# A change to a kernel

A Trainium2 kernel in raw Bass. Each change is traced through the code before it is run; then its result is given, and at the end why.

## The inputs

The reference program's inputs, by name, type and shape:

~~~text
L0_attn_a_hidden_states: float32 [2, 512, 512]
L0_attn_a_q_codes: int32 [512, 4096]
L0_attn_a_q_scales: float32 [4, 4096]
L0_attn_a_k_codes: int32 [512, 1024]
L0_attn_a_k_scales: float32 [4, 1024]
L0_attn_a_v_codes: int32 [512, 1024]
L0_attn_a_v_scales: float32 [4, 1024]
L0_attn_a_o_codes: int32 [4096, 512]
L0_attn_a_o_scales: float32 [32, 512]
L0_attn_b_Wq: float32 [512, 512]
L0_attn_b_Wk: float32 [512, 128]
L0_attn_b_Wv: float32 [512, 128]
L0_attn_b_Wo: float32 [512, 512]
L0_ffn_gate_w: float32 [8, 512]
L0_ffn_lora_A: float32 [8, 64, 512]
L0_ffn_lora_B: float32 [8, 512, 64]
~~~

## The kernel

This version passes the check below. Parts that the changes do not touch are left out, as marked.

~~~python
from contextlib import ExitStack
import numpy as np
import concourse.bass as bass
from concourse import mybir
F32 = mybir.dt.float32
F16 = mybir.dt.float16
BF16 = mybir.dt.bfloat16
I32 = mybir.dt.int32
U32 = mybir.dt.uint32
ALU = mybir.AluOpType
ACT = mybir.ActivationFunctionType
AX = mybir.AxisListType.X
P = 128
B, S, D = 2, 512, 512
TOK = B * S
NT = TOK // P
ST = S // P
KT = D // P
EPS = 1e-5
A_HEADS, KV_HEADS, A_HD = 32, 8, 128
# ... lines 21 to 24 left out
EXPERTS, RANK, TOP_K = 8, 64, 2
# ... lines 26 to 66 left out
HALF = NT // 2
GATE_BANK = [(7, 4), (5, 7)]
MT_BANK = [2, 0]
PEAK_BANK = 5
CTX_BANK = 5
SETS = 2 * KV_HEADS
B_STEPS = [(0, 0, 3), (0, 0, 2), (0, 0, 1), (0, 1, 3), (0, 1, 2), (0, 1, 1), (1, 0, 2), (1, 0, 3), (0, "max", 0),
           (1, 0, 1), (1, 1, 3)]
for _q in range(1, SETS):
    B_STEPS += [(_q, 1, 2)]
    B_STEPS += [(_q + 1, 0, 2), (_q + 1, 0, 3)] if _q + 1 < SETS else []
    B_STEPS += [(_q, 1, 1)]
    B_STEPS += [(_q + 1, 0, 1), (_q + 1, 1, 3)] if _q + 1 < SETS else []
# ... lines 80 to 86 left out
LOTS = (("lora_a", "gate", "lora_b"), ("b_q", "b_kv", "b_o"))
WEIGHTS = LOTS[0] + LOTS[1]
W_COLS = {"lora_a": KT * EXPERTS * RANK, "lora_b": KT * D, "b_q": KT * D, "b_kv": KT * 2 * KV_HEADS * B_HD,
          "b_o": KT * D, "gate": KT * EXPERTS}
# ... lines 91 to 102 left out
def ring_holder(kind, k, place):
    i = ring_place(kind, k) - 4
    while i >= -28:
        held, back = RING[i % 28], i < 0
        before = held[0] in ("cc", "oo")
        if place == "start":
            there = not back and held[0] == "n"
        elif place == "first":
            there = held[0] == "n" if back else not before
        elif place == "last":
            there = back or held[0] != "n"
        elif place == "tail":
# ... lines 115 to 121 left out
def build(nc, t_in, out):
    ctx = ExitStack()
    with ctx:
        def sb(name, shape, dt):
            return ctx.enter_context(nc.sbuf_tensor(name, shape, dt))
        def sem(name):
            return ctx.enter_context(nc.semaphore(name))
        banks = ctx.enter_context(nc.psum_tensor("bank", [P, 8, 512], F32))
        bank = [banks[:, i] for i in range(8)]
        x = sb("x", [P, NT, D], F32)
        xt = sb("xt", [P, 2, KT, TOK], F16)
        xt_hi, xt_lo = xt[:, 0], xt[:, 1]
        xn = sb("xn", [P, 2, D], F32)
        rows = sb("rows", [P, 2, 2, D], F16)
        ident = sb("ident", [P, P], F32)
# ... lines 137 to 142 left out
        iota_e = sb("iota_e", [P, EXPERTS], F32)
# ... lines 144 to 149 left out
        w_peaks = sb("w_peaks", [P, P], F32)
# ... lines 151 to 189 left out
        def sa(name, shape, dt):
            return a_ctx.enter_context(nc.sbuf_tensor(name, shape, dt))
        ocode = sa("ocode", [P, GROUP, D], I32)
        ocode_f = ocode[:].bitcast(F32)
        oscale = sa("oscale", [P, GROUP, D], F32)
# ... lines 195 to 206 left out
        wo_hi = sa("wo_hi", [P, 2, GROUP, D], F16)
        wo_lo = sa("wo_lo", [P, 2, GROUP, D], F16)
# ... lines 209 to 220 left out
        raw = {"lora_a": qcode_f.rearrange("p g n -> p (g n)"), "lora_b": qscale[:].rearrange("p g n -> p (g n)"),
               "gate": kvscale[:].rearrange("p i g n -> p (i g n)")[:, 0:W_COLS["gate"]],
# ... lines 223 to 230 left out
        ctx_b = sb("ctx_b", [P, NT, D], F32)
        hs = sb("hs", [P, 2, D], F32)
        mt_hi = sb("mt_hi", [P, 2, D], F16)
        mt_lo = sb("mt_lo", [P, 2, D], F16)
        lg = sb("lg", [P, NT, EXPERTS], F32)
# ... lines 236 to 243 left out
        chosen = sb("chosen", [P, NT, TOP_K, EXPERTS], F32)
        wfull = sb("wfull", [P, NT, EXPERTS], F32)
        hidden_ = ExitStack()
        hidden = hidden_.enter_context(nc.sbuf_tensor("hidden", [P, NT, EXPERTS * RANK], F32))
        hidden_.close()
        stage = ExitStack()
        def staged(name, shape, dt):
            return stage.enter_context(nc.sbuf_tensor(name, shape, dt))
        rq1 = staged("rq1", [P, 2, D], F32)
        rq2 = staged("rq2", [P, 2, D], F32)
# ... lines 254 to 273 left out
        d_raw, amaxw_done, redw, invw_done = ([sem(f"{n}{i}") for i in range(2)] for n in (
            "d_raw", "amaxw_done", "redw", "invw_done"))
# ... lines 276 to 291 left out
        d_turned, d_rows = ([sem(f"{n}{i}") for i in range(2)] for n in ("d_turned", "d_rows"))
        ctx_ps, ctxhi_done, ctx_done, o_ps, o_added = (sem(n) for n in (
            "ctx_ps", "ctxhi_done", "ctx_done", "o_ps", "o_added"))
        g_ps, dif_done, ex_done, gate_step, h_ps, h_done, hs_done, mt_ps, mthi_done, mt_done, y_ps, y_added = (
            sem(n) for n in ("g_ps", "dif_done", "ex_done", "gate_step", "h_ps", "h_done", "hs_done",
                             "mt_ps", "mthi_done", "mt_done", "y_ps", "y_added"))
# ... lines 298 to 302 left out
        d_sel, bs_ps, bs_read, bsplit, bsplit_done, bk_ps, bexp, brden, bctxt_ps, bctxt, bctx_ps, bctx = (
            sem(n) for n in ("d_sel", "bs_ps", "bs_read", "bsplit", "bsplit_done", "bk_ps", "bexp", "brden", "bctxt_ps",
                             "bctxt", "bctx_ps", "bctx"))
# ... lines 306 to 322 left out
        def rows_landed(c, t):
            return 16 * (HALF * (c // 2) + t // 2 + 1)
# ... lines 325 to 327 left out
        def _(sp):
            x_in = t_in["x"].rearrange("b s d -> (b s) d").rearrange("(t p) d -> p t d", p=P)
            sp.dma_start(scn, t_in["scales"]).then_inc(d_scale, 16)
            sp.dma_start(ident[:], t_in["ident"]).then_inc(d_ident, 16)
# ... lines 332 to 352 left out
            def turn_rows(c, t):
                sp.wait_ge(xt_done, NT * c + t + 1)
                sp.dma_start_transpose(xt[:, :, :, t * P:(t + 1) * P].rearrange("p i k n -> p (i k) n"),
                                       rows[:, t % 2].rearrange("p i n -> p (i n)")).then_inc(d_rows[t % 2], 16)
# ... lines 357 to 369 left out
            for t in range(NT):
                sp.wait_ge(y_added, NT + B * ST + t + 1)
# ... lines 372 to 374 left out
        def _(pool):
# ... lines 376 to 378 left out
            pool.iota(iota_e[:], pattern=[[1, EXPERTS]], base=0, channel_multiplier=0,
# ... lines 380 to 510 left out
            def largest():
                pool.wait_ge(amaxw_done[0], 3)
                pool.partition_all_reduce(pow_w[:, 0:3], amax_w[:, 0:3], P, bass.bass_isa.ReduceOp.max
                                          ).then_inc(redw[0], 1)
# ... lines 515 to 522 left out
            w_low("lora_a", 0, 4)
            ln_rsqrt(1, 2)
            w_low("lora_a", 1, 4)
            w_low("lora_a", 2, 4)
            w_low("lora_a", 3, 4)
            w_low("gate", 0, 1)
# ... lines 529 to 534 left out
            def weighted(ph):
                for t in range(NT):
                    if t % HALF == 0:
                        pool.wait_ge(wfull_done, 2 * ph + t // HALF + 1)
                    pool.wait_ge(h_done, NT * ph + t + 1)
                    if t >= 2:
                        pool.wait_ge(mt_ps, 2 * NT * ph + t - 1)
                    pool.tensor_tensor(hs[:, t % 2].rearrange("p (e r) -> p e r", e=EXPERTS),
                                       hidden[:, t].rearrange("p (e r) -> p e r", e=EXPERTS),
                                       wfull[:, t].unsqueeze(2).broadcast_to([P, EXPERTS, RANK]),
# ... lines 545 to 614 left out
            for q in range(SETS):
                if q + 1 < SETS:
# ... lines 617 to 625 left out
        def _(act):
            def ln_hi(c, t):
                act.wait_ge(xt_ps, NT * (c // 2) + t + 1)
                act.activation(xt_hi[:, :, t * P:(t + 1) * P],
                               bank[LN_BANK[c][t]][:].rearrange("p (k n) -> p k n", k=KT),
                               ACT.Copy, scale=X_UP).then_inc(xthi_done, 1)
            def row_hi(c, t):
                act.wait_ge(xn_ready, NT * c + t + 1)
                if c == 3 or t >= 2:
                    act.wait_ge(d_rows[t % 2], rows_landed(c, t) - 16)
                act.activation(rows[:, t % 2, 0], bank[XN_BANK[c][t % 2]][:], ACT.Copy, scale=X_UP).then_inc(xthi_done, 1)
# ... lines 637 to 656 left out
            def first_high(name):
# ... lines 658 to 667 left out
                act.activation(hi, w, ACT.Copy).then_inc(first_hi, 1)
# ... lines 669 to 693 left out
            def rope_hi(j, name):
# ... lines 695 to 697 left out
                act.activation((k_hi if kind == "k" else q_hi)[:, i], rt1[:, u % 2], ACT.Copy).then_inc(rothi_done, 1)
            def v_high(j, b):
                act.wait_ge(proj_ps, 12 * j + V_AT[b] + 1)
                act.activation(v_hi[:, b], bank[ring_bank("v", b)][:], ACT.Copy, scale=PROJ_DN
                               ).then_inc(vhi_done, 1)
            def a_exps(j, s):
                n = 8 * j + s
                act.wait_ge(smax_done, 4 * n + 4)
                act.activation(shift[:, s % 2], smax[:, s % 2], ACT.Copy, scale=c_score[:, 1:2]
# ... lines 707 to 712 left out
            def b_exps(q, which):
                home = GROUP * ((q + 1) % 2)
                if q == 1:
                    for i in range(2):
                        act.wait_ge(d_q[i], 16 * HALF)
                        act.wait_ge(d_k[i], 16 * HALF)
# ... lines 719 to 729 left out
            def b_ctx_out(quad):
                act.wait_ge(bctxt_ps, quad + 1)
                act.activation(ctx_t, bank[CTX_BANK][:], ACT.Copy).then_inc(bctxt, 1)
            def probs_high(j, s, first=False):
# ... lines 734 to 736 left out
                for i in PROB_ORDER:
                    c = A_ORDER.index(i)
                    act.activation(p_row[:, s % 2, HI_AT[i]:HI_AT[i] + P_STEP * i + 1:P_STEP], turned_back(i, s),
                                   ACT.Copy, scale=rden[:, s % 2, c:c + 1]).then_inc(phi_done, 1)
            def ctx_high(j, kind, s):
                act.wait_ge(ctx_ps, 8 * j + s + 1)
                act.activation(ctx_hi[:, s], bank[ring_bank(kind, s)][:], ACT.Copy, scale=1.0 / P_UP
# ... lines 744 to 808 left out
                rope_hi(j, ("q", 7))
                a_exps(j, 6)
                ctx_high(j, "c", 4)
                probs_high(j, 6)
                if not last:
                    rope_hi(j + 1, ("k", 0))
                    rope_hi(j + 1, ("q", 0))
                    codes(j, "o", ocode, ocode_f, d_code["o"], 16 * (j + 1) + 16, o_code)
                a_exps(j, 7)
                ctx_high(j, "c", 5)
                probs_high(j, 7)
                if not last:
                    rope_hi(j + 1, ("q", 1))
            act_norm(ST)
            rope_hi(0, ("k", 0))
            ln_hi(0, ST)
            rope_hi(0, ("q", 0))
            act_norm(ST + 1)
            codes(0, "o", ocode, ocode_f, d_code["o"], 16, o_code)
            rope_hi(0, ("q", 1))
            ln_hi(0, ST + 1)
            act_norm(ST + 2)
            group(0, True, False)
            with act.Fori(1, KV_HEADS - 1) as j:
                group(j, False, False)
            group(KV_HEADS - 1, False, True)
            def w_scale(n):
                i = WEIGHTS.index(n)
                act.wait_ge(invw_done[i // 3], 1)
                act.activation(raw[n], raw[n], ACT.Copy, scale=inv_w[:, i:i + 1]).then_inc(w_scaled, 1)
            def w_high(n):
                act.wait_ge(w_scaled, WEIGHTS.index(n) + 1)
                act.activation(w_hi[n][:], raw[n], ACT.Copy).then_inc(whi_done, 1)
            w_scale("lora_a")
            ctx_high(KV_HEADS - 1, "cc", 6)
            w_high("lora_a")
            w_scale("gate")
            w_high("gate")
            row_hi(1, 0)
            row_hi(1, 1)
            ctx_high(KV_HEADS - 1, "cc", 7)
            row_hi(1, 2)
            w_scale("lora_b")
            row_hi(1, 3)
            w_high("lora_b")
            row_hi(1, ST)
            beside = [(w, n) for n in LOTS[1] for w in (w_scale, w_high)]
            def m_high(m, src_scale):
                act.wait_ge(mt_ps, m + 1)
                act.activation(mt_hi[:, m % 2], bank[MT_BANK[m % 2]][:],
                               ACT.Copy, scale=src_scale).then_inc(mthi_done, 1)
            def gate_exp(ph, h):
                ts = slice(h * HALF, (h + 1) * HALF)
                act.wait_ge(dif_done, 2 * ph + h + 1)
# ... lines 863 to 869 stand in the diff
                for t in range(3):
                    h_out(ph, t)
                    row_hi(c, 5 + t)
                for t in range(3, NT - 1):
# ... lines 874 to 889 stand in the diff
                i2 = t % 2
                act.wait_ge(bk_mul, t + 1)
                act.activation(heads_v(bv, t), bank[6 + t % 2][:, P:2 * P].rearrange("p (h d) -> p h d", d=B_HD),
                               ACT.Copy, scale=PROJ_DN_B).then_inc(bv_done, 1)
                act.wait_ge(bq_rot, t + 1)
                if t >= 2:
                    act.wait_ge(d_q[t % 2], 16 * (t // 2))
                st = q_stack[:, i2].rearrange("p (h a e d) -> p h a e d", h=B_HEADS, a=2, e=2)
                rq = rq1[:, i2].rearrange("p (h d) -> p h d", d=B_HD).unsqueeze(2)
                act.activation(st[:, :, 0], rq.broadcast_to([P, B_HEADS, 2, B_HD]), ACT.Copy).then_inc(bq_hi, 1)
                act.wait_ge(bk_rot, t + 1)
                if t >= 2:
                    act.wait_ge(d_k[t % 2], 16 * (t // 2))
                st = k_stack[:, i2].rearrange("p (h e a d) -> p h e a d", h=KV_HEADS, e=4, a=2)
                rk = rk1[:, i2].rearrange("p (h d) -> p h d", d=B_HD).unsqueeze(2)
                act.activation(st[:, :, :, 0], rk.broadcast_to([P, KV_HEADS, 4, B_HD]), ACT.Copy).then_inc(bk_hi, 1)
            def stack_again(t):
                act.wait_ge(bq_once, t + 1)
                st = q_stack[:, t % 2].rearrange("p (h a e d) -> p h a e d", h=B_HEADS, a=2, e=2)
                act.activation(st[:, :, 1, 1], st[:, :, 1, 0], ACT.Copy).then_inc(bq_lo, 1)
            ln_hi(2, 0)
            ln_hi(2, 1)
            for t in range(NT):
                if t + 2 < NT:
                    ln_hi(2, t + 2)
                stack_high(t)
                stack_again(t)
            for q in range(SETS + 2):
                if q < SETS:
                    b_exps(q, range(LOADS - 1))
                if 1 <= q <= SETS:
                    b_ctx_out(q - 1)
                if q < SETS:
                    b_exps(q, range(LOADS - 1, LOADS))
            row_hi(3, 0)
# ... lines 925 to 934 stand in the diff
        def _(pe):
            def three(out_ap, a_hi, a_lo, b_hi, b_lo, k, n, stop=True):
                pe.matmul(out_ap, a_hi, b_hi, start=(k == 0), stop=False)
                pe.matmul(out_ap, a_hi, b_lo, start=False, stop=False)
                return pe.matmul(out_ap, a_lo, b_hi, start=False, stop=(stop and k == n - 1))
            def ln_t(c, t):
                pe.wait_ge(xn_ready, NT * c + t + 1)
                if t >= 2:
                    pe.wait_ge(xt_done, NT * c + t - (c > 0 or t != NT - 1))
                for k in range(KT):
                    mm = pe.transpose(bank[LN_BANK[c][t]][:, k * P:(k + 1) * P],
                                      xn[:, t % 2, k * P:(k + 1) * P], ident[:])
                mm.then_inc(xt_ps, 1)
            def keep_busy(k, n):
                for _ in range(n):
                    pe.matmul(bank[k][:, 0:S - P], mask_w[:, 0:P], mask_w[:, 0:S - P], start=True, stop=True)
            pe.wait_ge(d_ident, 16)
            pe.wait_ge(amaxq_done, 4)
            pe.transpose(bank[2][0:4, 0:P], amax_q[:], ident[:]).then_inc(redq, 1)
            pe.wait_ge(consts, 4)
            pe.wait_ge(top_done, 4)
            pe.matmul(bank[3][:, 0:4], ones_q[:], diag_q[:], start=True, stop=True).then_inc(redq, 1)
            pe.wait_ge(consts, 5)
            keep_busy(4, 12)
            for t in range(ST):
                ln_t(0, t)
                keep_busy(4, 2 if t < ST - 1 else 4)
            pe.wait_ge(xt_done, ST)
            def ring_wait(j, kind, k, place):
                held = ring_holder(kind, k, place)
                if held is None or place == "start" and (kind, k) == ("q", 1):
                    return
                name, i, back = held
                if name in ("c", "cc"):
                    pe.wait_ge(ctx_done, 8 * (j - back - (name == "cc")) + i + 1)
                elif name in ("o", "oo"):
                    pe.wait_ge(o_added, NT * (j - back - (name == "oo")) + i + 1)
                elif name == "n":
                    pe.wait_ge(proj_read, 12 * (j - back + 1) + PROJ_AT[i] + 1)
                else:
                    pe.wait_ge(proj_read, 12 * (j - back) + PROJ_AT[name, i] + 1)
            def project(j, kind, s, place):
                o_ap = bank[ring_bank(kind, s, place == "start")]
                ring_wait(-1 if place == "start" else j - ((kind, s) in AHEAD), kind, s, place)
                b = s if kind != "q" else s // GROUP
                cols = slice(b * S, (b + 1) * S)
                if (kind, s) == ("k", 0):
                    pe.wait_ge(kv_w, 2 * j + 1)
                if (kind, s) == ("v", 0):
                    pe.wait_ge(kv_w, 2 * j + 2)
                if kind == "q" and b == 0:
                    pe.wait_ge(q_w, 4 * j + s + 1)
                if (kind, s) == ("q", 3) and place == "first":
                    pe.wait_ge(proj_read, PROJ_AT["q", 1] + 1)
# ... lines 989 to 1156 left out
                scores(0, 5, True)
                project(0, "q", 7, "first")
                a_pv(0, "c", 3, 0, "first")
                project(1, "k", 0, "first")
                scores(0, 6, True)
                project(1, "q", 0, "first")
                a_pv(0, "c", 4, 0, "first")
                a_out(0, 0, "o", 0, 0, "first")
                a_out(0, 0, "o", 1, 0, "first")
                scores(0, 7, True)
                project(1, "q", 1, "first")
                a_pv(0, "c", 5, 0, "first")
                a_out(0, 0, "o", 2, 0, "first")
            project(0, "k", 0, "start")
            project(0, "q", 0, "start")
            project(0, "q", 1, "start")
            ln_t(0, ST)
            project(0, "q", 2, "first")
            ln_t(0, ST + 1)
            first_group()
            with pe.Fori(0, KV_HEADS // 2 - 1) as i:
                group(2 * i + 1, 1, "middle")
                group(2 * i + 2, 0, "middle")
            group(KV_HEADS - 1, 1, "last")
            tail()
            def turn(m, src, ready, count):
                pe.wait_ge(ready, count)
                if m >= 2:
                    pe.wait_ge(mt_done, m - 1)
                bk = bank[MT_BANK[m % 2]]
                for k in range(KT):
                    mm = pe.transpose(bk[:, k * P:(k + 1) * P], src[:, k * P:(k + 1) * P], ident[:])
                mm.then_inc(mt_ps, 1)
            def second(m, name):
                wh = w_hi[name][:].rearrange("p (k n) -> p k n", k=KT)
                wl = w_lo[name][:].rearrange("p (k n) -> p k n", k=KT)
                pe.wait_ge(mt_done, m + 1)
                if m >= 2:
                    pe.wait_ge(y_added, m - 1)
                for k in range(KT):
                    ks = slice(k * P, (k + 1) * P)
                    mm = three(bank[y_bank(m)][:], mt_hi[:, m % 2, ks], mt_lo[:, m % 2, ks], wh[:, k], wl[:, k], k, KT)
                mm.then_inc(y_ps, 1)
            def wide(out_ap, t, name, n, ks=range(KT)):
                wh = w_hi[name][:].rearrange("p (k n) -> p k n", k=KT)
                wl = w_lo[name][:].rearrange("p (k n) -> p k n", k=KT)
                ts = slice(t * P, (t + 1) * P)
                for k in ks:
                    mm = three(out_ap, xt_hi[:, k, ts], xt_lo[:, k, ts], wh[:, k], wl[:, k], k, KT)
                return mm
            def experts(ph):
                c = 1 + 2 * ph
                m0, f0 = ph * 2 * NT, ph * NT
# ... lines 1210 to 1216 stand in the diff
                    if t == NT - 3 and ph == 0:
                        pe.wait_ge(amaxw_done[1], 3)
                        pe.transpose(bank[PEAK_BANK][0:3, 0:P], amax_w[:, 3:6], ident[:]).then_inc(redw[1], 1)
                    if t == HALF:
                        if ph == 0:
                            pe.wait_ge(o_added, NT * KV_HEADS)
                        else:
# ... lines 1224 to 1237 stand in the diff
                pe.wait_ge(h_done, f0 + NT - 1)
                for t in range(NT):
                    if t + 1 < NT:
                        turn(m0 + t + 1, hs[:, (t + 1) % 2], hs_done, f0 + t + 2)
                    elif ph == 0:
                        pe.wait_ge(mt_done, NT - 1)
                        ln_t(2, 0)
                    second(m0 + t, "lora_b")
                if ph == 0:
                    ln_t(2, 1)
            experts(0)
            def b_mask(out_at):
                for n in range(2):
                    w = B_MASK_W + n * P
                    m = B_MASK + n * P // 2
                    for f in range(2):
                        rows = slice(f * P // 2, (f + 1) * P // 2)
                        mm = pe.matmul(out_at[f][:, n * P // 2:(n + 1) * P // 2], sel[rows, w:w + P],
                                       sel[rows, m:m + P // 2], start=False, stop=(n == 1))
                return mm
            def b_scores(q, c, i):
                j, b = set_place(q)
                at = STEP_AT[q, c, i]
                if j == 0 and (c, i) in ((0, 3), (0, 2)):
                    for i2 in range(2):
                        pe.wait_ge(d_q[i2], 16 * ST // 2 * (b + 1))
                        pe.wait_ge(d_k[i2], 16 * ST // 2 * (b + 1))
                if at >= 2:
                    pe.wait_ge(bs_read, at - 1)
                tiles = ((2, P), (0, 0)) if i == 2 else ((i, 0),)
                for ti, o in tiles:
                    for f in range(2):
                        rows = slice(f * P // 2, (f + 1) * P // 2)
                        pe.matmul(bank[step_bank(at) + f][:, o:o + (ti + 1) * P],
                                  qt_b[rows, 2 * j + c, b * S + ti * P:b * S + (ti + 1) * P],
                                  kt_b[rows, j, b * S:b * S + (ti + 1) * P], start=True, stop=False)
                    mm = b_mask([bank[step_bank(at) + f][:, o + ti * P:o + (ti + 1) * P] for f in range(2)])
                mm.then_inc(bs_ps, 1)
            def b_turn_max(q):
                at = STEP_AT[q, "max", 0]
                pe.wait_ge(bs_read, at - 1)
                pe.wait_ge(bsplit_done, q + 1)
                if q == 0:
                    pe.wait_ge(eye_done, 1)
                for i in range(ST):
                    mm = pe.matmul(bank[2 * (at % 2)][:, i * P:(i + 1) * P], m_stack[:, i], ident_b[:], start=True,
                                   stop=True)
                mm.then_inc(bs_ps, 1)
            def key_scores(q, c, f, kt, out_ap):
                j, b = set_place(q)
                rows = slice(f * P // 2, (f + 1) * P // 2)
                pe.matmul(out_ap, kt_b[rows, j, b * S + kt * P:b * S + (kt + 1) * P],
                          qt_b[rows, 2 * j + c, b * S + kt * P:(b + 1) * S], start=True, stop=False)
            def less_max(q, c, f, kt, out_ap):
# ... lines 1292 to 1314 left out
            def project_q(t, first=True, last=True):
# ... lines 1316 to 1319 left out
                mm = wide(bank[t % 2][:], t, "b_q", D, range(0 if first else KT // 2, KT if last else KT // 2))
                if last:
                    mm.then_inc(bq_ps, 1)
            def project_kv(t):
                if t < 2:
                    pe.wait_ge(y_added, NT - 1 + t)
                else:
                    pe.wait_ge(bv_done, t - 1)
                wide(bank[6 + t % 2][:, 0:2 * P], t, "b_kv", 2 * P).then_inc(bkv_ps, 1)
# ... lines 1329 to 1360 left out
            def b_pv(quad, kt):
                j, b = set_place(quad)
                if kt == 0:
                    if quad:
                        pe.wait_ge(bctx, quad)
# ... lines 1366 to 1374 left out
            def b_ctx_turn(quad):
                pe.wait_ge(bctxt, quad + 1)
                for t in range(ST):
                    mm = pe.transpose(bank[CTX_BANK][:, t * P:(t + 1) * P], ctx_t[:, t * P:(t + 1) * P], ident[:])
                mm.then_inc(bctx_ps, 1)
            for q in range(SETS + 2):
                here = q < SETS
                ahead = q + 1 < SETS
                ahead2 = q + 2 < SETS
                back = 1 <= q <= SETS
                if ahead:
                    b_scores(q + 1, 1, 2)
                if q == 0:
                    keep_busy(CTX_BANK, 3)
                if here and q:
                    b_keys(q, 0)
                if q >= 2:
                    b_ctx_turn(q - 2)
                if q == SETS - 1:
                    turn(NT, ctx_b[:, 0], bctx, KV_HEADS)
                    turn(NT + 1, ctx_b[:, 1], bctx, KV_HEADS)
                if q == SETS + 1:
                    second(NT + 3, "b_o")
                if ahead2:
                    b_scores(q + 2, 0, 2)
                    b_scores(q + 2, 0, 3)
                if here:
                    b_keys(q, 1)
                if back:
                    b_pv(q - 1, 0)
                if here:
                    b_keys(q, 2)
                if q == SETS - 1:
                    pe.wait_ge(wlo_done, 9 + 4 + 2 + 4)
                    second(NT, "b_o")
                if ahead:
                    b_scores(q + 1, 1, 1)
                if back:
                    b_pv(q - 1, 1)
                if here:
                    b_keys(q, 3)
                if q == 0:
                    keep_busy(CTX_BANK, 3)
                if ahead2:
                    b_scores(q + 2, 0, 1)
                    b_scores(q + 2, 1, 3)
                if back:
                    b_pv(q - 1, 2)
                if here:
                    b_keys(q, 4)
                if q == 0:
                    keep_busy(CTX_BANK, 4)
                if ahead:
                    b_turn_max(q + 1)
                if back:
                    b_pv(q - 1, 3)
                if q == SETS - 1:
                    turn(NT + 2, ctx_b[:, 2], bctx, KV_HEADS)
                    second(NT + 1, "b_o")
# ... lines 1434 to 1443 stand in the diff
        def _(dve):
            def power_of_two(value, inv, c, red, done, largest, steps):
                dve.wait_ge(red, steps)
                dve.tensor_scalar(value[:, c], largest, 1e-30, None, ALU.max).then_inc(red, 1)
                dve.wait_ge(red, steps + 1)
                dve.tensor_single_scalar(value[:, c].bitcast(U32), value[:, c].bitcast(U32), 0x7F800000,
                                         ALU.bitwise_and).then_inc(red, 1)
                dve.wait_ge(red, steps + 2)
                dve.reciprocal(inv[:, c], value[:, c]).then_inc(red, 1)
                dve.wait_ge(red, steps + 3)
                dve.tensor_scalar(inv[:, c], inv[:, c], W_UP, None, ALU.mult).then_inc(done, 1)
                dve.wait_ge(done, 1)
            def ln_stats(c, t):
                i = 3 * (NT * c + t)
                dve.bn_stats(bn[:, t], x[:, t]).then_inc(ln_stat, 1)
                dve.wait_ge(ln_stat, i + 1)
                dve.bn_aggr(mv[:, t], bn[:, t]).then_inc(ln_stat, 1)
                dve.wait_ge(ln_stat, i + 2)
                dve.tensor_scalar(mv[:, t, 1:2], mv[:, t, 1:2], EPS, None, ALU.add).then_inc(ln_stat, 1)
            def ln_norm(c, t):
                i = NT * c + t
                if c % 2:
                    dve.wait_ge(xt_done, i - 1)
                elif t >= 2:
                    dve.wait_ge(xt_ps, NT * (c // 2) + t - 1)
                dve.wait_ge(ln_rstd, i + 1)
                to = bank[XN_BANK[c][t % 2]][:] if c % 2 else xn[:, t % 2]
                dve.tensor_scalar(to, x[:, t], mv[:, t, 0:1], rstd[:, t:t + 1], ALU.subtract,
                                  ALU.mult).then_inc(xn_ready, 1)
            def row_lo(c, t):
                dve.wait_ge(xthi_done, NT * c + t + 1)
                dve.scalar_tensor_tensor(out=rows[:, t % 2, 1], in0=bank[XN_BANK[c][t % 2]][:], scalar=X_UP,
                                         in1=rows[:, t % 2, 0], op0=ALU.mult, op1=ALU.subtract).then_inc(xt_done, 1)
            def ln_lo(c, t):
                dve.wait_ge(xthi_done, NT * c + t + 1)
                dve.scalar_tensor_tensor(out=xt_lo[:, :, t * P:(t + 1) * P],
                                         in0=bank[LN_BANK[c][t]][:].rearrange("p (k n) -> p k n", k=KT),
                                         scalar=X_UP, in1=xt_hi[:, :, t * P:(t + 1) * P], op0=ALU.mult,
                                         op1=ALU.subtract).then_inc(xt_done, 1)
            def ln_factor(t):
                dve.wait_ge(ln_rstd, t + 1)
                dve.tensor_scalar(ln_shift[:, t - ST:t - ST + 1], mv[:, t, 0:1], rstd[:, t:t + 1], -1.0, ALU.mult,
                                  ALU.mult).then_inc(shift_ready, 1)
            off = 0
            dve.wait_ge(d_scale, 16)
            for i, n in enumerate(QUANT):
                w = QUANT_COLS[n]
                dve.tensor_reduce(amax_q[:, i:i + 1], scn[:, off:off + w], AX, ALU.max,
                                  apply_absolute_value=True).then_inc(amaxq_done, 1)
                off += w
            dve.wait_ge(redq, 1)
            dve.tensor_reduce(top_q[:], bank[2][0:4, 0:P], AX, ALU.max).then_inc(top_done, 1)
            dve.wait_ge(top_done, 1)
            dve.tensor_scalar(top_q[:], top_q[:], 1e-30, None, ALU.max).then_inc(top_done, 1)
# ... lines 1498 to 1501 left out
            dve.tensor_scalar(diag_q[:], ident[0:4, 0:4], top_q[:, 0:1], None, ALU.mult).then_inc(top_done, 1)
# ... lines 1503 to 1514 left out
            for t in range(2, ST):
                dve.wait_ge(d_x[t], 16)
                ln_stats(0, t)
                ln_norm(0, t - 2)
            for t in range(2, ST):
                ln_lo(0, t - 2)
                ln_norm(0, t)
# ... lines 1522 to 1596 left out
            def w_factors(lot):
                c = slice(3 * lot, 3 * lot + 3)
                power_of_two(pow_w, inv_w, c, redw[lot], invw_done[lot], bank[PEAK_BANK][:, P:P + 3] if lot else pow_w[:, c],
                             4 if lot else 1)
                p = {n: pow_w[:, i:i + 1] for i, n in enumerate(WEIGHTS)}
                if lot == 0:
                    dve.tensor_tensor(c_ffn[:], p["lora_a"], p["lora_b"], ALU.mult).then_inc(chain, 1)
                    dve.tensor_scalar(c_gate[:], p["gate"], 1.0 / (X_UP * W_UP), None, ALU.mult).then_inc(chain, 1)
# ... lines 1605 to 1615 left out
            def group(j, first, last):
# ... lines 1617 to 1653 left out
                if last:
                    w_largest("lora_a")
                    w_largest("gate")
# ... lines 1657 to 1715 left out
            ln_norm(1, 0)
            ln_norm(1, 1)
            row_lo(1, 0)
            row_lo(1, 1)
            ctx_low(KV_HEADS - 1, "cc", 7)
            o_add(KV_HEADS - 1, "oo", 3, True)
            ln_norm(1, 2)
            row_lo(1, 2)
            o_add(KV_HEADS - 1, "oo", 4, True)
            ln_norm(1, 3)
            o_add(KV_HEADS - 1, "oo", 5, True)
            row_lo(1, 3)
            o_add(KV_HEADS - 1, "oo", 6, True)
            ln_norm(1, 4)
            o_add(KV_HEADS - 1, "oo", 7, True)
            row_lo(1, 4)
            ln_norm(1, 5)
            ln_norm(1, 6)
            w_largest("b_o")
            row_lo(1, 5)
            w_largest("b_kv")
            row_lo(1, 6)
            ln_norm(1, 7)
            row_lo(1, 7)
            dve.wait_ge(redw[1], 1)
            dve.tensor_reduce(w_peak[0:3], bank[PEAK_BANK][0:3, 0:P], AX, ALU.max).then_inc(redw[1], 1)
            dve.wait_ge(redw[1], 2)
            dve.tensor_copy(w_peaks[0:3], w_peak[0:3].broadcast_to([3, P])).then_inc(redw[1], 1)
# ... lines 1744 to 1748 left out
            pair = [P, HALF, TOP_K]
            all_e = [P, HALF, TOP_K, EXPERTS]
            def gate_choice(ph, h):
                ts = slice(h * HALF, (h + 1) * HALF)
                tiles = range(h * HALF, (h + 1) * HALF)
                dve.wait_ge(g_ps, NT * ph + (h + 1) * HALF)
                step(dve.tensor_copy(lg[:, ts], bank[GATE_BANK[ph][h]][:, 0:HALF * EXPERTS].rearrange(
                    "p (t e) -> p t e", t=HALF)))
# ... lines 1757 to 1767 left out
            def gate_weights(ph, h):
                ts = slice(h * HALF, (h + 1) * HALF)
# ... lines 1770 to 1781 left out
            def y_add(m, t, factor):
                dve.wait_ge(y_ps, m + 1)
                dve.scalar_tensor_tensor(out=x[:, t], in0=bank[y_bank(m)][:], scalar=factor[:, 0:1], in1=x[:, t],
                                         op0=ALU.mult, op1=ALU.add).then_inc(y_added, 1)
            def eye():
                dve.tensor_copy(ident_b[:], ident[:]).then_inc(eye_done, 1)
            def y_stats(m, t, factor, after):
                y_add(m, t, factor)
                dve.wait_ge(y_added, m + 1)
                ln_stats(after, t)
            def experts(ph):
# ... lines 1793 to 1801 left out
                for t in range(NT):
# ... lines 1803 to 1807 left out
                    if t == NT - 1:
                        ln_norm(2, 1)
                        ln_lo(2, 0)
                        ln_norm(2, 2)
# ... lines 1812 to 1815 left out
                    if t == NT - 3:
                        ln_norm(2, 0)
# ... lines 1818 to 1830 left out
            def b_ctx(quad):
# ... lines 1832 to 1836 left out
                dve.tensor_tensor(ctx_b[:, b * ST:(b + 1) * ST, j * GROUP * B_HD:(j + 1) * GROUP * B_HD].rearrange(
                                      "p t (h d) -> p t h d", d=B_HD),
                                  ps[:, :, :, 0:B_HD], rden_b[:].unsqueeze(3).broadcast_to([P, ST, GROUP, B_HD]),
                                  ALU.mult).then_inc(bctx, 1)
# ... lines 1841 to 1867 left out
            for t in range(NT - 2):
                rope_q(t)
                rope_k(t)
                ln_lo(2, t + 2)
                if t + 3 < NT:
                    ln_norm(2, t + 3)
            rope_q(NT - 2)
            rope_k(NT - 2)
            b_max(0, 0, 3)
            b_max(0, 0, 2)
            b_max(0, 0, 1)
            rope_q(NT - 1)
            b_max(0, 1, 3)
            b_max(0, 1, 2)
            rope_k(NT - 1)
            b_max(0, 1, 1)
            b_max(1, 0, 2)
            b_max(1, 0, 3)
            b_max_out(0)
            b_max(1, 0, 1)
            b_max(1, 1, 3)
            def m_both(m):
                dve.wait_ge(mt_ps, m + 1)
                dve.tensor_copy(mt_hi[:, m % 2], bank[MT_BANK[m % 2]][:]).then_inc(mthi_done, 1)
                m_low(m, 1.0)
            def out_add(t):
                y_add(NT + t, t, c_out_b)
                dve.wait_ge(y_added, NT + t + 1)
                ln_stats(3, t)
            for q in range(SETS + 2):
                ahead = q + 1 < SETS
                ahead2 = q + 2 < SETS
                if ahead:
                    b_max(q + 1, 1, 2)
                if q >= 2:
                    b_ctx(q - 2)
                if ahead2:
                    b_max(q + 2, 0, 2)
                    b_max(q + 2, 0, 3)
                if ahead:
                    b_max(q + 1, 1, 1)
                if ahead2:
                    b_max(q + 2, 0, 1)
                    b_max(q + 2, 1, 3)
                if ahead:
                    b_max_out(q + 1)
                if q == SETS - 1:
                    m_both(NT)
                    m_both(NT + 1)
                    m_both(NT + 2)
                    out_add(0)
                if q == SETS:
                    out_add(1)
                    dve.wait_ge(bexp, LOADS * SETS)
                    ln_norm(3, 0)
                    m_both(NT + 3)
# ... lines 1924 to 1944 stand in the diff
            experts(1)
def constants():
    pos = np.arange(S, dtype=np.float32)
    inv = (np.float32(1.0) / np.float32(10000.0) ** (np.arange(0, A_HD, 2, dtype=np.float32) / np.float32(A_HD)))
    f = pos[:, None] * inv.astype(np.float32)[None, :]
    cos, sin = np.cos(f).T.astype(np.float32), np.sin(f).T.astype(np.float32)
    cos_a = np.concatenate([cos, cos]) * np.float32(PROJ_DN)
    sin_a = np.concatenate([sin, -sin]) * np.float32(PROJ_DN)
    theta, factor, hi, lo, ctx_len = 500000.0, 32.0, 4.0, 1.0, 1024
    idx = np.arange(0, B_HD, 2, dtype=np.float32) / np.float32(B_HD)
    freq = np.float32(1.0 / (2.0 * np.pi)) * (np.float32(theta) ** (-idx)).astype(np.float32)
    scaled = np.where(freq < lo / ctx_len, freq / np.float32(factor), freq)
    smooth = np.clip((ctx_len * freq - np.float32(lo)) / np.float32(hi - lo), 0.0, 1.0).astype(np.float32)
    mid = (1 - smooth) * (freq / np.float32(factor)) + smooth * freq
    freq = np.where((freq >= lo / ctx_len) & (freq <= hi / ctx_len), mid, scaled).astype(np.float32)
    phase = (np.float32(2.0 * np.pi) * pos)[:, None] * freq[None, :]
    table = lambda a: np.ascontiguousarray(
        (a.astype(np.float32) * np.float32(PROJ_DN_B)).reshape(ST, P, -1).transpose(1, 0, 2))
    sin_b = table(np.concatenate([-np.sin(phase), np.sin(phase)], axis=1)).reshape(P, ST, 2, B_HD // 2)
    i = np.arange(P)
    mask = np.where(i[None, :] <= i[:, None], 0.0, MASKED).astype(np.float32)
    pair = np.where(i % 64 < 6, i % 64 // 3, -1)
    sel = np.repeat(-(pair[:, None] == np.arange(2)[None, :]).astype(np.float32), P, axis=1)
    eye, none = np.eye(64), np.zeros((64, 64))
    last = none.copy()
    last[63] = 1.0
    ahead = mask[:64, :64].astype(np.float64)
    weights = [[eye, none], [last, eye * (1.0 - last)]]
    factors = [ahead, ahead + MASKED * last]
    half = np.concatenate([w for pair_ in weights for w in pair_] + factors, axis=1)
    sel = np.concatenate([sel, np.tile(half, (2, 1))], axis=1).astype(np.float32)
    return {"ident": np.eye(P, dtype=np.float32), "mask": mask, "cos_a": cos_a.astype(np.float32),
            "sin_a": sin_a.astype(np.float32), "cos_b": table(np.cos(phase)), "sin_b": sin_b, "sel": sel}
def kernel(**inputs):
    import concourse.bacc as bacc
    from concourse.bass_utils import run_bass_kernel_spmd
    a = {n: np.asarray(v) for n, v in inputs.items()}
    pre = "L0_attn_a_"
    tiles = lambda w: w.reshape(KT, P, -1).transpose(1, 0, 2).reshape(P, -1)
    def even_odd(w, heads):
        return w.reshape(-1, heads, A_HD // 2, 2).swapaxes(2, 3).reshape(w.shape)
    def by_group(w):
        return w.reshape(KT, P, KV_HEADS, -1).transpose(2, 1, 0, 3)
    def scales_by_group(w):
        return w.reshape(KT, KV_HEADS, -1).transpose(1, 0, 2).reshape(-1)
    q, k = even_odd(a[pre + "q_codes"], A_HEADS), even_odd(a[pre + "k_codes"], KV_HEADS)
    qs, ks = even_odd(a[pre + "q_scales"], A_HEADS), even_odd(a[pre + "k_scales"], KV_HEADS)
    scales = [v.reshape(P, -1) for v in (scales_by_group(qs), scales_by_group(ks), scales_by_group(a[pre + "v_scales"]),
                                         a[pre + "o_scales"])]
    lora_a, lora_b = a["L0_ffn_lora_A"], a["L0_ffn_lora_B"]
    arrays = {
        "x": a[pre + "hidden_states"], "scales": np.concatenate(scales, axis=1),
        "q_codes": by_group(q), "k_codes": by_group(k), "v_codes": by_group(a[pre + "v_codes"]),
        "o_codes": a[pre + "o_codes"].reshape(KV_HEADS, GROUP, P, D).transpose(0, 2, 1, 3),
        "q_scales": scales_by_group(qs), "k_scales": scales_by_group(ks),
        "v_scales": scales_by_group(a[pre + "v_scales"]), "o_scales": a[pre + "o_scales"].reshape(-1),
        "lora_a": tiles(lora_a.reshape(EXPERTS * RANK, D).T),
        "lora_b": tiles(lora_b.transpose(0, 2, 1).reshape(EXPERTS * RANK, D)),
        "b_q": tiles(a["L0_attn_b_Wq"]), "b_o": tiles(a["L0_attn_b_Wo"]),
        "b_kv": tiles(np.concatenate([a["L0_attn_b_Wk"], a["L0_attn_b_Wv"]], axis=1)),
        "gate": tiles(a["L0_ffn_gate_w"].T),
# ... lines 2006 to 2011 left out
    out = nc.dram_tensor("out", (B, S, D), F32, kind="ExternalOutput").ap()
# ... lines 2013 to 2015 left out
~~~

## The check

Each version is built for the chip and then run in the instruction-level simulator with its race detector on. The run must end, and the outputs must be finite and agree with the reference within bounds. A version can fail by a data race, a semaphore race, a deadlock, NaN or inf, wrong values, a read of memory that it has not written, or a refusal by the build. The simulator fills memory that was never written with NaN and refuses most reads of bytes that still belong to an earlier tile. The race detector takes semaphore waits and drains, with what follows from them, as order. Queue order serves between TensorE's matmuls and transposes, except in the row-tile case below; on another engine it does not order a compute instruction's write after an earlier compute instruction's read, whatever the distance. It also counts as data races, when nothing orders them, two engines on one PSUM bank and 32-partition quadrant, reads included; two matmuls from different row tiles of one tiling mode into one bank and quadrant; and two Pool instructions in which different Q7 cores both read or both write the same 16 partitions, the cores being counted from each operand's start partition. A wait on an engine's compute instruction covers its earlier compute instructions. Most reads of SBUF or PSUM bytes last written under another tensor's name are refused, padding included.

## Change 1, to the kernel above

~~~diff
--- before.py
+++ after.py
@@ -863,7 +863,8 @@
                 act.activation(ex[:, ts], dif[:, ts], ACT.Exp, scale=c_gate[:, 0:1]).then_inc(ex_done, 1)
             def h_out(ph, t):
                 act.wait_ge(h_ps, NT * ph + t + 1)
-                act.activation(hidden[:, t], bank[t % 2][:], ACT.Copy).then_inc(h_done, 1)
+                act.activation(hidden[:, t], bank[1 if ph and t == 0 else t % 2][:], ACT.Copy
+                               ).then_inc(h_done, 1)
             def experts(ph):
                 c = 1 + 2 * ph
                 m0 = ph * 2 * NT
@@ -874,16 +875,16 @@
                     h_out(ph, t)
                     if t == 3:
                         gate_exp(ph, 0)
-                    if ph == 0 and t > HALF:
-                        w, n = beside[t - HALF - 1]
+                    if ph == 0 and t == HALF + 1:
+                        w, n = beside[0]
                         w(n)
                 m_high(m0, PROJ_DN_B)
                 gate_exp(ph, 1)
                 h_out(ph, NT - 1)
                 for t in range(1, NT):
                     m_high(m0 + t, PROJ_DN_B)
-                    if ph == 0 and t < 5:
-                        w, n = beside[t + 1]
+                    if ph == 0 and t < len(beside):
+                        w, n = beside[t]
                         w(n)
             experts(0)
             def stack_high(t):
@@ -925,10 +926,10 @@
             m_high(NT + ST, 1.0)
             row_hi(3, 1)
             m_high(NT + ST + 1, 1.0)
+            row_hi(3, 2)
             m_high(NT + ST + 2, 1.0)
-            row_hi(3, 2)
+            row_hi(3, 3)
             m_high(NT + ST + 3, 1.0)
-            row_hi(3, 3)
             row_hi(3, 4)
             experts(1)
         @block.tensor
@@ -1210,7 +1211,10 @@
                 if ph == 0:
                     pe.wait_ge(wlo_done, 5)
                     pe.wait_ge(o_added, NT * (KV_HEADS - 1) + 3)
-                for t in range(NT):
+                for t in range(ph, NT):
+                    if t == NT - 1 and ph == 0:
+                        pe.wait_ge(redw[1], 3)
+                        pe.transpose(bank[PEAK_BANK][:, P:P + 3], w_peaks[0:3], ident[0:3, 0:3]).then_inc(redw[1], 1)
                     pe.wait_ge(d_rows[t % 2], rows_landed(c, t))
                     if t == 1 and ph == 0:
                         pe.wait_ge(o_added, NT * (KV_HEADS - 1) + 6)
@@ -1224,14 +1228,13 @@
                             pe.wait_ge(y_added, 2 * NT)
                     e0 = t % HALF * EXPERTS
                     wide(bank[GATE_BANK[ph][t // HALF]][:, e0:e0 + EXPERTS], t, "gate", EXPERTS).then_inc(g_ps, 1)
-                    if t == NT - 1 and ph == 0:
-                        pe.wait_ge(redw[1], 3)
-                        pe.transpose(bank[PEAK_BANK][:, P:P + 3], w_peaks[0:3], ident[0:3, 0:3]).then_inc(redw[1], 1)
                     if t == NT - 1:
                         pe.wait_ge(xt_done, NT * (c + 1))
                         turn(m0, hs[:, 0], hs_done, f0 + 1)
                     if t >= 2:
                         pe.wait_ge(h_done, f0 + t - 1)
+                    elif ph == 1:
+                        pe.wait_ge(h_done, f0 + 1)
                     wide(bank[t % 2][:], t, "lora_a", D).then_inc(h_ps, 1)
                 if ph == 0:
                     pe.wait_ge(wlo_done, 9)
@@ -1434,10 +1437,18 @@
                 if q == SETS:
                     turn(NT + 3, ctx_b[:, 3], bctx, KV_HEADS)
                     second(NT + 2, "b_o")
+            def first_tile():
+                pe.wait_ge(d_rows[0], rows_landed(3, 0))
+                pe.wait_ge(bctx, SETS)
+                wide(bank[GATE_BANK[1][0]][:, 0:EXPERTS], 0, "gate", EXPERTS).then_inc(g_ps, 1)
+                pe.wait_ge(y_added, NT + ST)
+                wide(bank[1][:], 0, "lora_a", D).then_inc(h_ps, 1)
             turn(NT + ST, ctx_b[:, ST], bctx, SETS)
             for t in range(ST, NT):
                 if t + 1 < NT:
                     turn(NT + t + 1, ctx_b[:, t + 1], bctx, SETS)
+                if t == ST:
+                    first_tile()
                 second(NT + t, "b_o")
             experts(1)
         @block.vector
@@ -1924,21 +1935,24 @@
                     row_lo(3, 0)
                     out_add(2)
             out_add(3)
+            ln_norm(3, 1)
             m_low(NT + ST, 1.0)
-            ln_norm(3, 1)
+            row_lo(3, 1)
+            ln_norm(3, 2)
             for t in range(ST, NT):
                 if t + 1 < NT:
                     m_low(NT + t + 1, 1.0)
+                if t == 4:
+                    row_lo(3, 2)
+                if t == 5:
+                    row_lo(3, 3)
                 out_add(t)
                 if t == 4:
-                    row_lo(3, 1)
-                if t == 5:
-                    ln_norm(3, 2)
+                    ln_norm(3, 3)
                 if t == 6:
-                    row_lo(3, 2)
-            ln_norm(3, 3)
-            ln_norm(3, 4)
-            for t in range(3, NT):
+                    ln_norm(3, 4)
+            ln_norm(3, 5)
+            for t in range(4, NT):
                 row_lo(3, t)
                 if t + 2 < NT:
                     ln_norm(3, t + 2)
~~~

### Trace

1. Hunks in order.
 - ACT `h_out`: ph 1, t = 0 reads bank 1 instead of bank 0 into `hidden`.
 - ACT `experts`: the `beside` weight work is spread differently (`w_scaled`, `whi_done`).
 - ACT tail: `row_hi(3,2)` and `row_hi(3,3)` move one place earlier (`rows`, `xthi_done`).
 - PE `experts`: the loop starts at `ph`, and the peak transpose (bank 5, `redw[1]`) moves to the head of t = 7.
 - PE `experts`: t = 1 of ph 1 gains a wait on `h_done`.
 - PE: new `first_tile` (bank 5 gate, bank 1 lora_a; `g_ps`, `h_ps`).
 - DVE tail: `ln_norm`/`row_lo` of c = 3 are reordered (`xn_ready`, `xt_done`).

2. Is any `beside` entry lost or run twice? `beside` has 6 entries: scale and high for b_q, b_kv, b_o. Before: t = 5, 6 gave 0, 1, and then t = 1..4 gave 2..5. Now t = 5 gives 0, and `beside[t]` for t = 1..5 gives 1..5. Each runs once in the same order, so the counts of `w_scaled` and `whi_done` keep their meaning. Only `w_high("b_q")` is later, after `m_high(1)`. That needs `mt_ps` 2, hence Pool's `hs_done` 2. A Pool `w_low("b_q")` placed before tile 1 of `weighted(0)` would block this, but the Pool lines that place it are left out, and no printed line shows it.

3. Can the moved peak transpose hang? ACT after `h_out(0,5)` runs `w_scale("b_q")`, which waits for `invw_done[1]` and so for the transpose. PE reaches t = 7 after t = 6, whose `h_done` wait is 0+6-1 = 5, met by `h_out(0,4)`. The transpose wants `redw[1]` 3: PE gives 1 at t = 5, and DVE gives 2 and 3 after `row_lo(1,7)`. That needs `row_hi(1,7)`, which ACT issues after `h_out(0,2)`. No cycle. The write to bank 5 columns 128..130 follows DVE's read of that bank through the `redw[1]` wait. Ph 0 gates use banks 7 and 4. Increment 4 then comes from PE, as `power_of_two` expects for lot 1.

4. `first_tile`, gate part: who last touched bank 5? `CTX_BANK` is 5: `b_ctx_turn` writes it and DVE `b_ctx` reads it. `pe.wait_ge(bctx, SETS)` asks for all 16, so these readers are done, and ACT's `b_ctx_out` reads precede them by `bctxt`. Each gate's start clears the bank's bits but not its data, as the Trainium skill's PSUM page states. Tile 0's finished 8 columns therefore survive the starts of tiles 1..3. `second(12..15)` would disturb it only if `y_bank` gave 5; before the change, gate 0 went there with only `y_added` 14 known, so 14 and 15 are not there. `y_bank` itself is left out.

5. Is xt tile 0 landed? `rows_landed(3,0)` = 16*(4+0+1) = 80 on `d_rows[0]`. Could tile 2's transfer fill that count early? `row_hi(3,2)` waits for 96-16 = 80, and its transfer waits for `xt_done` 27 from `row_lo(3,2)`, which waits for `row_hi(3,2)`. The second transfer cannot start before the first landed, so the sharing hazard of the Trainium skill's DMA page does not arise.

6. `first_tile`, bank 1: does the data survive until ACT reads it? The order on PE is `turn(12)`, `turn(13)`, `first_tile`, `second(12)`, `turn(14)`, `second(13)`, `turn(15)`, `second(14)`, `second(15)`. `MT_BANK` is banks 2 and 0, so the turns avoid bank 1, which explains the choice of bank. `y_bank`'s body is left out. The older order wrote tile 1 to bank 1 knowing only `y_added` 14, so m = 14 and 15 are not in bank 1. The wait of `y_added` 16 before bank 7 at t = `HALF` agrees with that. The new wait `y_added` 12 covers m up to 11. The c = 3 row banks are not bank 1 either, as rows 3..7 were then still being normalised while bank 1 took tile 1. Earlier score readers of bank 1 are behind `bctx` 16. Nothing printed contradicts survival.

7. Bank reuse inside ph 1. `h_out(1,0)` reads bank 1 after `h_ps` 9. PE t = 1 waits `h_done` 8+1 = 9 before bank 1. t = 2 writes bank 0 after `h_done` 9; the last user there, `turn(15)`, was drained by `second(15)`'s `mt_done` 16. t = 3 wants 10, so `h_out(1,1)` has read bank 1. t = 7 wants 14. `g_ps` and `h_ps` still rise in tile order from PE alone, so 8 per phase hold. Tile 0 carries no ph 1 wait of the loop that is skipped.

8. DVE order: does `ln_norm` wait for its own later work? `ln_norm(3,t)` needs `xt_done` 23+t.
 - t = 1 wants 24, all of c = 2.
 - t = 2 wants 25, from `row_lo(3,0)` before `out_add(2)`.
 - t = 3 wants 26: `row_lo(3,1)` is earlier.
 - t = 4 wants 27: `row_lo(3,2)` ran in loop trip 4.
 - t = 5 wants 28: `row_lo(3,3)` ran in trip 5.
 - t = 6 and t = 7 want 29 and 30, each just after rows 4 and 5.
 Tiles 4 and 5 have had their `out_add` before their `ln_norm`. The loop from 4 runs rows 4..7 once. `ln_rstd` for tiles 2 and 3 is now needed before `out_add(4)`; their statistics came from `out_add(2)` and `out_add(3)`, though Pool's c = 3 lines are left out.

9. ACT, DVE and PE together.
 - DVE does `ln_norm(3,1)`, and then `m_low(12)` needs `m_high(12)`, which comes before `row_hi(3,1)` on ACT.
 - `row_lo(3,1)` wants `xthi_done` 26, given by `row_hi(3,1)`. `m_high(13)` follows; `turn(13)` precedes `first_tile` on PE.
 - `first_tile` wants `y_added` 12, from `out_add(3)`, fed by `second(11)`, which is already issued.
 - Trip 4: `m_low(13)`, then `row_lo(3,2)` wants `row_hi(3,2)`, which ACT does right after `m_high(13)`; `xn_ready` 27 is already given.
 - Trip 5: `m_low(14)` wants `turn(14)` after `second(12)` (`mt_done` 13, given); `row_hi(3,3)` wants `xn_ready` 28 from trip 4 and `d_rows[1]` 80.
 - Trip 6: `m_high(15)` wants `turn(15)` with `mt_done` 14; trip 7 follows `second(15)`.
 - `row_hi(3,4)` wants `ln_norm(3,4)` from trip 6 and `d_rows[0]` 96.
 Every wait is met by earlier work.

10. Do the `rows` slots race? `row_hi(3,3)` overwrites slot 1 only after `d_rows[1]` 80, the completed transfer of row 1, and `row_lo(3,3)` follows by `xthi_done`. The XN bank of row 3 is rewritten by `ln_norm(3,5)` after `xt_done` 28, behind both readers.

11. Weighing: no printed line yields a fault. The riskiest new access is the lora_a product kept in bank 1 across `second(12..15)`. It is guarded in front by `pe.wait_ge(y_added, NT + ST)` and behind by the `h_done` wait at t = 1. The remaining doubts are the unseen `y_bank` and Pool's order. The forecast is a pass.

Verdict before the run: it passes the check (chance of passing: 77 in 100).

### Result

The version passed the check.

## Why change 1 passed

A near version failed with a data race:

~~~text
PsumBankConflict: PSUM bank conflict (core 0): Activation READ(bank) and the earlier PE WRITE(bank) both use PSUM bank 0, partitions 0-31, and nothing orders them: the earlier instruction is PE instruction #6712 and engine Activation is only synchronized with PE instructions through #6708.
Prior Instruction I-8578 :  PE Matmult out=[dt.float32@bank_set+384:[[4096, 128], [1, 128]]] in=[dt.float32@ident_set:[[128, 128], [1, 128]], dt.float32@hs_set+896:[[1024, 128], [1, 128]]] start_tensor_calc=True stop_tensor_calc=True is_transpose=True tile_size=(128, 128) tile_position=(0, 0)  update:S[mt_ps]++1
[cut]
~~~

From that version to this one:

~~~diff
--- before.py
+++ after.py
@@ -864,5 +864,6 @@
             def h_out(ph, t):
                 act.wait_ge(h_ps, NT * ph + t + 1)
-                act.activation(hidden[:, t], bank[(t + ph) % 2][:], ACT.Copy).then_inc(h_done, 1)
+                act.activation(hidden[:, t], bank[1 if ph and t == 0 else t % 2][:], ACT.Copy
+                               ).then_inc(h_done, 1)
             def experts(ph):
                 c = 1 + 2 * ph
@@ -1233,5 +1234,7 @@
                     if t >= 2:
                         pe.wait_ge(h_done, f0 + t - 1)
-                    wide(bank[(t + ph) % 2][:], t, "lora_a", D).then_inc(h_ps, 1)
+                    elif ph == 1:
+                        pe.wait_ge(h_done, f0 + 1)
+                    wide(bank[t % 2][:], t, "lora_a", D).then_inc(h_ps, 1)
                 if ph == 0:
                     pe.wait_ge(wlo_done, 9)
~~~

The version holds because tile 7 of phase 1 still ends in bank 1. After its lora_a loop PE runs `pe.wait_ge(h_done, f0 + NT - 1)`, with f0 = 8 a wait for 15. That covers ACT's reads of tiles 0 to 6, not tile 7. Next comes `turn(m0 + 1, ...)`, m = 17, whose bank is `MT_BANK[1]`, 0. With `bank[t % 2]`, tile 6's bank 0 has been read and tile 7 sits in bank 1.

The near version used `bank[(t + ph) % 2]`, which put tile 7 in bank 0. The message's PE write is a transpose to `bank_set+384` from `hs_set+896`: k = 3 of `hs[:, 1]` into bank 0, updating `mt_ps`. That fits `turn(17)`. The Activation read is likely `h_out(1, 7)`, ordered by `h_ps` only through #6708, likely tile 7's last matmul, four before #6712.

The version keeps only tile 0 swapped, so tiles 0 and 1 share bank 1. The added `pe.wait_ge(h_done, f0 + 1)` waits for 9, which `h_out(1, 0)` gives; dropping that wait was not run. The deciding rule, two engines on one PSUM bank and quadrant need an order, stands in the message and in the Trainium skill's PSUM page, which calls the collision a hardware error.

The trace in hindsight. The forecast was right. Step 7 came nearest: it closed the sharing of bank 1 by tiles 0 and 1 with `h_done` 9. It stopped at "t = 7 wants 14" and did not follow tile 7 against `turn(17)` in bank 0, where the near version failed.

Step 2 is false in "Only `w_high("b_q")` is later": entries 2 to 5 also move, each from after `m_high(t)` with t = 1 to 4 to t = 2 to 5. Step 8 is false in "`ln_rstd` for tiles 2 and 3 is now needed before `out_add(4)`": that holds for tile 2 only, as `ln_norm(3, 3)` runs in trip 4 after `out_add(4)`.

Steps 2, 4, 6 and 8 lean on left-out lines: Pool's order, `y_bank`, the row banks, the c = 3 statistics. The pass settles these doubts for the simulator, and no fault was named.

To carry over. When a change moves a matmul result to another PSUM bank in an alternating pair, check the last trip against the next PE write after the loop, and count which reads the wait between them covers.
